# A change to a kernel

A Trainium2 kernel in raw Bass. Each change is traced through the code before it is run; then its result is given, and at the end why.

## The inputs

The reference program's inputs, by name, type and shape:

~~~text
x: float32 [16, 128, 256]
cond_2048: float32 [16, 256]
L0_cond_coupling: float32 [256, 256]
L0_cond_bias: float32 [256]
L0_ffn_W_router: float32 [8, 256]
L0_ffn_W_sgate: float32 [1, 256]
L0_ffn_Ws_gate_up: float32 [256, 1408]
L0_ffn_Ws_down: float32 [704, 256]
L0_ffn_We_gate_up: float32 [8, 256, 352]
L0_ffn_We_down: float32 [8, 176, 256]
~~~

## The kernel

This version passes the check below.

~~~python
import math
import numpy as np
from contextlib import ExitStack
import concourse.bass as bass
from concourse import mybir
F32 = mybir.dt.float32
F16 = mybir.dt.float16
BF16 = mybir.dt.bfloat16
U32 = mybir.dt.uint32
ALU = mybir.AluOpType
ACT = mybir.ActivationFunctionType
AX = mybir.AxisListType
P = 128
B, T, N = 16, 128, 256
KC = N // P
CB = KC * B
STEPS = 8
BLOCKS = T // STEPS
TOK = STEPS * B
STAGES = 4 * STEPS
E, I_MOE, I_SH = 8, 176, 704
F = E * I_MOE + I_SH
TILES = -(-F // P)
FP = TILES * P
GROUP = 4
GROUPS = -(-TILES // GROUP)
DT, EPSILON, ALPHA, BETA, CLAMP = 0.01, 0.08, 0.7, 0.8, 20.0
C = [0.5 * DT, 0.5 * DT, DT, DT / 6.0]
SHIFT = ALPHA / BETA
A1 = C[0] * EPSILON
PB = A1 * BETA
PG = A1 * C[0]
W3 = 11184811 / 2.0 ** 25
W1 = 1.0 - 2.0 * W3
P_IN_Q = [1.0 - PB, 2.0 * (1.0 - PB + PB ** 2), (1.0 - 2.0 * PB + 2.0 * PB ** 2 - 2.0 * PB ** 3) / 3.0]
P_NEXT = 1.0 - PB / 3.0 * (6.0 - 6.0 * PB + 4.0 * PB ** 2 - 2.0 * PB ** 3)
Q_NEXT = [PG / 3.0 * x for x in (1.0 - 2.0 * PB + 2.0 * PB ** 2 - 2.0 * PB ** 3, 2.0 - 2.0 * PB + 2.0 * PB ** 2,
                                 2.0 - 2.0 * PB, 1.0)]
R2_Q1 = 1.0 - PG
R3_Q1 = 1.0 + 2.0 * PB * PG
R3_Q2 = -2.0 * PG
R4_Q1 = -W3 - 2.0 * PB ** 2 * PG / 3.0
R4_Q2 = W3 + 2.0 * PB * PG / 3.0
R4_Q3 = 2.0 * W3 - 2.0 * PG / 3.0
assert np.float32(R3_Q1) == 1.0
SQUARE = [math.sqrt(c / 3.0) for c in C]
LINEAR = [C[0] + 1.0, C[1], C[2], C[3] + W1]
P_LOW, P_HIGH = C[0] * (-CLAMP - SHIFT), C[0] * (CLAMP - SHIFT)
UP_AT = list(range(2, 19))
SILU_AT = [s + 1 for s in UP_AT]
HIDE_AT = [s + 2 for s in UP_AT]
SPREAD_AT = [12, 15, 19, 23, 27]
COPY_AT = [SPREAD_AT[j // GROUP] + 1 + (j % GROUP) // 2 for j in range(TILES)]
WEIGH_AT = list(range(13, 30))
DOWN_AT = [19, 19, 20, 20, 21, 21, 22, 22, 23, 24, 25, 26, 27, 28, 29, 30, 31]
assert len(UP_AT) == len(DOWN_AT) == len(WEIGH_AT) == TILES and len(SPREAD_AT) == GROUPS
assert all(w >= max(s, c) and d > w for w, s, c, d in zip(WEIGH_AT, HIDE_AT, COPY_AT, DOWN_AT))
WARM = [6, 10, 1, 1, 1, 1, 1, 1, 1, 1, 1, 1, 0, 1, 1, 0, 1, 1, 1, 0, 0, 0, 0, 2, 5, 5, 5, 2, 5, 5, 5, 5]
DRIVES = (C[0], C[2], C[3])
ROUTE_OPS = 7
ROUTE_AT = {1: (0, 1), 2: (2,), 4: (3,), 5: (4,), 6: (5,), 7: (6,)}
FINISH_AT = [2, 3]
def program(nc, x, cond, coupling, bias, w_up, w_down, w_route, identity, spread, iota, e_base, out):
    ctx = ExitStack()
    with ctx:
        def sb(name, shape, dt=F32):
            return ctx.enter_context(nc.sbuf_tensor(name, shape, dt))
        def pb(name):
            return ctx.enter_context(nc.psum_tensor(name, [P, 512], F32))
        def sem(name):
            return ctx.enter_context(nc.semaphore(name))
        xs = sb("xs", [P, T, KC, B])
        cf = sb("cf", [P, KC, N])
        bias_s = sb("bias_s", [P, KC])
        wf = sb("wf", [P, KC, 2, F])
        wd = sb("wd", [P, TILES, N])
        wr = sb("wr", [P, KC, E + 1])
        ident = sb("ident", [P, P])
        ident_b = sb("ident_b", [P, P], BF16)
        sel = sb("sel", [96, FP], BF16)
        iota_s = sb("iota_s", [P, E])
        e_s = sb("e_s", [P, E])
        ones = sb("ones", [P, P])
        c16 = sb("c16", [P, 2, KC, N], F16)
        w16 = sb("w16", [P, 2, KC, 2, FP], F16)
        drive = sb("drive", [P, T, 3, KC, B])
        bias_c = sb("bias_c", [P, 3, KC])
        most = sb("most", [P, 2])
        most1 = sb("most1", [1, 2])
        ebits = sb("ebits", [P, 2], U32)
        scale = sb("scale", [P, 2])
        unscale = sb("unscale", [P, 2])
        c_un = sb("c_un", [P, 4])
        q_trace = sb("q_trace", [P, KC, STEPS, B])
        q_raw = sb("q_raw", [P, KC, B])
        q_in = [None] + [sb(f"q{k}", [P, KC, B]) for k in (2, 3, 4)]
        p_first = sb("p_first", [P, KC, B])
        p_now = sb("p_now", [P, KC, B])
        p_sum = sb("p_sum", [P, KC, B])
        th_hi = sb("th_hi", [P, KC, B], F16)
        th_lo = sb("th_lo", [P, KC, B], F16)
        th = sb("th", [P, KC, B])
        square = sb("square", [P, KC, B])
        cubic = sb("cubic", [P, KC, B])
        force = sb("force", [P, KC, B])
        p_factor = sb("p_factor", [P, 4, KC * B])
        p_part = sb("p_part", [P, 4, KC * B])
        rest = [sb(f"rest{k}", [P, KC, B]) for k in (1, 2, 3, 4)]
        base = sb("base", [P, 3, KC * B])
        base3 = sb("base3", [P, KC, B])
        q1_part = sb("q1_part", [P, KC, B])
        base4 = sb("base4", [P, KC, B])
        q2_part = sb("q2_part", [P, KC, B])
        base42 = sb("base42", [P, KC, B])
        q_hi = sb("q_hi", [P, KC, TOK], F16)
        q_lo = sb("q_lo", [P, KC, TOK], F16)
        logit = sb("logit", [P, E + 1])
        top = sb("top", [P, 1])
        shifted = sb("shifted", [P, E])
        expo = sb("expo", [P, E])
        best = sb("best", [P, 8])
        which = sb("which", [P, 8], U32)
        which_f = sb("which_f", [P, 2])
        total = sb("total", [P, 1])
        share = sb("share", [P, 1])
        prob = sb("prob", [P, 2])
        first = sb("first", [P, E])
        second = sb("second", [P, E])
        gate_t = sb("gate_t", [P, 1])
        comb = sb("comb", [P, E + 1])
        comb_r = sb("comb_r", [P, E + 1])
        comb3 = sb("comb3", [P, 3, 32], BF16)
        comb_t = sb("comb_t", [96, TOK], BF16)
        comb_s = sb("comb_s", [P, TILES, TOK])
        act_s = sb("act_s", [P, 4, TOK])
        hidden = sb("hidden", [P, TILES, TOK])
        out_s = sb("out_s", [P, KC, TOK])
        coup_ps = pb("coup_ps")
        route_ps = pb("route_ps")
        up_ps = [pb(f"up_ps{i}") for i in range(4)]
        down_ps = pb("down_ps")
        warm_ps = pb("warm_ps")
        comb_tp = route_ps[0:96, 64:128].bitcast(BF16)
        in_core = sem("in_core")
        in_const = sem("in_const")
        in_x = sem("in_x")
        in_w = sem("in_w")
        in_wd = sem("in_wd")
        setup_v = sem("setup_v")
        setup_t = sem("setup_t")
        setup_a = sem("setup_a")
        zeroed = sem("zeroed")
        q_ready = sem("q_ready")
        q_clipped = sem("q_clipped")
        hi_ready = sem("hi_ready")
        tanh_ready = sem("tanh_ready")
        squared = sem("squared")
        lo_ready = sem("lo_ready")
        coupled = sem("coupled")
        cubed = sem("cubed")
        forced = sem("forced")
        rested = sem("rested")
        p_summed = sem("p_summed")
        p_clipped = sem("p_clipped")
        rest1_ready = sem("rest1_ready")
        p_parted = sem("p_parted")
        based = sem("based")
        based_q = sem("based_q")
        parted = sem("parted")
        q_split = sem("q_split")
        logits_ready = sem("logits_ready")
        routed = sem("routed")
        exp_ready = sem("exp_ready")
        gate_ready = sem("gate_ready")
        prob_ready = sem("prob_ready")
        turned = sem("turned")
        turned_copied = sem("turned_copied")
        spread_ready = sem("spread_ready")
        comb_copied = sem("comb_copied")
        up_ready = sem("up_ready")
        silu_ready = sem("silu_ready")
        hidden_ready = sem("hidden_ready")
        weighed = sem("weighed")
        down_ready = sem("down_ready")
        out_ready = sem("out_ready")
        stored = sem("stored")
        SETUP_V = 21
        PARTS = 6
        BASE_Q = 5
        block = ctx.enter_context(nc.Block())
        def q0_of(i):
            return q_trace[:, :, (i - 1) % STEPS, :]
        def blocks(block_of):
            for b in range(BLOCKS):
                block_of(b, b - 1 if b else None)
        @block.sync
        def _(sync):
            sync.dma_start(cf[:], coupling).then_inc(in_core, 16)
            sync.dma_start(q_trace[:, :, STEPS - 1, :], cond).then_inc(in_core, 16)
            sync.dma_start(q_raw[:], cond).then_inc(in_core, 16)
            sync.dma_start(p_first[:], cond).then_inc(in_core, 16)
            sync.dma_start(bias_s[:], bias).then_inc(in_core, 16)
            sync.dma_start(ident[:], identity).then_inc(in_const, 16)
            sync.dma_start(xs[:], x).then_inc(in_x, 16)
            sync.dma_start(wf[:], w_up).then_inc(in_w, 16)
            sync.dma_start(wr[:], w_route).then_inc(in_const, 16)
            sync.dma_start(sel[:], spread).then_inc(in_const, 16)
            sync.dma_start(iota_s[:], iota).then_inc(in_const, 16)
            sync.dma_start(e_s[:], e_base).then_inc(in_const, 16)
            sync.dma_start(wd[:, 0:TILES - 1, :], w_down[0:(TILES - 1) * P, :].rearrange(
                "(j p) n -> p j n", p=P)).then_inc(in_wd, 16)
            sync.dma_start(wd[0:F % P, TILES - 1, :], w_down[(TILES - 1) * P:F, :]).then_inc(in_wd, 16)
            def store(f):
                sync.wait_ge(out_ready, KC * (f + 1))
                sync.dma_start(out[:, :, bass.ts(f, TOK)], out_s[:]).then_inc(stored, 16)
            for f in range(BLOCKS):
                store(f)
            sync.wait_ge(stored, 16 * BLOCKS)
        @block.scalar
        def _(act):
            act.wait_ge(zeroed, 1)
            nc.scalar.activation(gate_t[:], gate_t[:], ACT.Silu)
            act.wait_ge(in_core, 5 * 16)
            for d, c in enumerate(DRIVES):
                nc.scalar.activation(bias_c[:, d, :], bias_s[:], ACT.Copy, bias=-c * SHIFT, scale=c
                                     ).then_inc(setup_a, 1)
            act.wait_ge(setup_a, 3)
            act.wait_ge(in_x, 16)
            for m in range(KC):
                for d, c in enumerate(DRIVES):
                    nc.scalar.activation(drive[:, :, d, m, :], xs[:, :, m, :], ACT.Identity,
                                         bias=bias_c[:, d, m:m + 1], scale=c).then_inc(setup_a, 1)
            def tanh(b, st):
                if st % 4:
                    q = q_in[st % 4]
                else:
                    q = q_raw
                if isinstance(b, int) and b == 0 and st == 0:
                    act.wait_ge(in_core, 5 * 16)
                else:
                    act.wait_ge(q_ready, b * STAGES + st)
                nc.scalar.activation(th_hi[:], q[:], ACT.Tanh).then_inc(hi_ready, 1)
                nc.scalar.activation(th[:], q[:], ACT.Tanh).then_inc(tanh_ready, 1)
                if st % 4 == 0:
                    t = (b * STAGES + st) // 4
                    if t:
                        act.wait_ge(q_clipped, t)
                    q = q0_of(st // 4)
                else:
                    q = q[:]
                nc.scalar.activation(square[:], q, ACT.Square, scale=SQUARE[st % 4]).then_inc(squared, 1)
            def ffn(f, st):
                if st == 0:
                    act.wait_ge(q_clipped, (f + 1) * STEPS)
                    if not (isinstance(f, int) and f == 0):
                        act.wait_ge(up_ready, f * TILES)
                    nc.scalar.copy(q_hi[:], q_trace[:].rearrange("p m t b -> p m (t b)")).then_inc(q_split, 1)
                if st == 2:
                    act.wait_ge(routed, f * ROUTE_OPS + 1)
                    nc.scalar.activation(gate_t[:], logit[:, E:E + 1], ACT.Tanh, scale=0.5).then_inc(gate_ready, 1)
                if st == 5:
                    act.wait_ge(routed, f * ROUTE_OPS + 5)
                    nc.scalar.mul(prob[:], best[:, 0:2], share[:, 0:1]).then_inc(prob_ready, 1)
                if st in (8, 9):
                    act.wait_ge(parted, f * PARTS + (2, 4)[st - 8])
                    if st == 8:
                        nc.scalar.copy(comb3[:, 0, 0:E + 1], comb[:]).then_inc(parted, 1)
                    else:
                        nc.scalar.copy(comb3[:, 1, 0:E + 1], comb_r[:]).then_inc(parted, 1)
                if st == SPREAD_AT[0] - 1:
                    act.wait_ge(turned, f + 1)
                    nc.scalar.copy(comb_t[:], comb_tp).then_inc(turned_copied, 1)
                for j in range(TILES):
                    if SILU_AT[j] == st:
                        act.wait_ge(up_ready, f * TILES + j + 1)
                        if not (isinstance(f, int) and f * TILES + j < 4):
                            act.wait_ge(hidden_ready, f * TILES + j - 3)
                        nc.scalar.activation(act_s[:, j % 4, :], up_ps[j % 4][:, 0:TOK], ACT.Silu,
                                             scale=unscale[:, 1:2]).then_inc(silu_ready, 1)
                    if COPY_AT[j] == st:
                        act.wait_ge(spread_ready, f * GROUPS + j // GROUP + 1)
                        if not (isinstance(f, int) and f == 0):
                            act.wait_ge(weighed, f * TILES + j - TILES + 1)
                        nc.scalar.copy(comb_s[:, j, :], route_ps[:, (j % GROUP) * TOK:(j % GROUP + 1) * TOK]
                                       ).then_inc(comb_copied, 1)
            def one_block(b, f):
                for st in range(STAGES):
                    tanh(b, st)
                    if f is not None:
                        if isinstance(f, int) and st == 0:
                            act.wait_ge(setup_v, SETUP_V)
                        ffn(f, st)
            blocks(one_block)
            for st in range(STAGES):
                ffn(BLOCKS - 1, st)
        @block.tensor
        def _(pe):
            def largest(n, col):
                pe.wait_ge(setup_v, n)
                nc.tensor.matmul(route_ps[0:1, 0:P], most[:, col:col + 1], ident[:], start=True,
                                 stop=True).then_inc(setup_t, 1)
                pe.wait_ge(setup_v, n + 1)
                nc.tensor.matmul(route_ps[:, 0:1], ones[0:1, :], most1[0:1, col:col + 1], start=True,
                                 stop=True).then_inc(setup_t, 1)
            pe.wait_ge(in_const, 5 * 16)
            largest(1, 0)
            largest(10, 1)
            def couple(b, st):
                pe.wait_ge(hi_ready, b * STAGES + st + 1)
                if isinstance(b, int) and b == 0 and st == 0:
                    pe.wait_ge(setup_v, 9)
                for part in range(2):
                    for m in range(KC):
                        for k in range(KC):
                            nc.tensor.matmul(coup_ps[:, m * B:(m + 1) * B], c16[:, part, k, m * P:(m + 1) * P],
                                             th_hi[:, k, :], start=part == m == k == 0, stop=False,
                                             skip_group_check=True)
                pe.wait_ge(lo_ready, b * STAGES + st + 1)
                for m in range(KC):
                    for k in range(KC):
                        last = nc.tensor.matmul(coup_ps[:, m * B:(m + 1) * B], c16[:, 0, k, m * P:(m + 1) * P],
                                                th_lo[:, k, :], start=False, stop=True, skip_group_check=True)
                last.then_inc(coupled, 1)
            def ffn(f, st):
                first_block = isinstance(f, int) and f == 0
                if st == 0:
                    pe.wait_ge(q_clipped, (f + 1) * STEPS)
                    if not first_block:
                        pe.wait_ge(comb_copied, f * TILES)
                    for k in range(KC):
                        last = nc.tensor.matmul(route_ps[:, 0:E + 1], q_trace[:, k, :, :], wr[:, k, :],
                                                start=k == 0, stop=k == KC - 1)
                    last.then_inc(logits_ready, 1)
                if st == SPREAD_AT[0] - 2:
                    pe.wait_ge(parted, (f + 1) * PARTS)
                    nc.tensor.transpose(comb_tp, comb3[:].rearrange("p a b -> p (a b)"), ident_b[:]
                                        ).then_inc(turned, 1)
                for g in range(GROUPS):
                    if SPREAD_AT[g] == st:
                        if g == 0:
                            pe.wait_ge(turned_copied, f + 1)
                        else:
                            pe.wait_ge(comb_copied, f * TILES + g * GROUP)
                        tiles = range(g * GROUP, min(TILES, (g + 1) * GROUP))
                        for j in tiles:
                            last = nc.tensor.matmul(route_ps[:, (j % GROUP) * TOK:(j % GROUP + 1) * TOK],
                                                    sel[:, j * P:(j + 1) * P], comb_t[:], start=True, stop=True)
                        last.then_inc(spread_ready, 1)
                for j in range(TILES):
                    if UP_AT[j] == st:
                        if j == 0:
                            pe.wait_ge(q_split, 2 * (f + 1))
                        if not (isinstance(f, int) and f * TILES + j < 4):
                            pe.wait_ge(hidden_ready, f * TILES + j - 3)
                        for h in range(2):
                            n = 0
                            for k in range(KC):
                                for part, q in ((0, q_hi), (0, q_lo), (1, q_hi)):
                                    last = nc.tensor.matmul(
                                        up_ps[j % 4][:, h * TOK:(h + 1) * TOK],
                                        w16[:, part, k, h, j * P:(j + 1) * P], q[:, k, :],
                                        start=n == 0, stop=n == 3 * KC - 1)
                                    n += 1
                        last.then_inc(up_ready, 1)
                for j in range(TILES):
                    if DOWN_AT[j] == st:
                        pe.wait_ge(weighed, f * TILES + j + 1)
                        if j == 0 and not first_block:
                            pe.wait_ge(out_ready, KC * f)
                        for m in range(KC):
                            last = nc.tensor.matmul(down_ps[:, m * TOK:(m + 1) * TOK],
                                                    wd[:, j, m * P:(m + 1) * P], hidden[:, j, :],
                                                    start=j == m == 0, stop=j == TILES - 1,
                                                    skip_group_check=True)
                        last.then_inc(down_ready, 1)
            def one_block(b, f):
                for st in range(STAGES):
                    couple(b, st)
                    if f is not None:
                        if isinstance(f, int) and st == 0:
                            pe.wait_ge(in_wd, 2 * 16)
                            pe.wait_ge(setup_v, SETUP_V)
                        ffn(f, st)
                        for _ in range(WARM[st]):
                            nc.tensor.matmul(warm_ps[:, 0:P], c16[:, 0, 0, 0:P], c16[:, 0, 0, 0:P],
                                             start=True, stop=True)
            blocks(one_block)
            for st in range(STAGES):
                ffn(BLOCKS - 1, st)
        @block.vector
        def _(dve):
            done = [0]
            def step(ins):
                done[0] += 1
                ins.then_inc(setup_v, 1)
                dve.wait_ge(setup_v, done[0])
            nc.vector.memset(gate_t[:], 0.0).then_inc(zeroed, 1)
            nc.vector.memset(ones[:], 1.0)
            for x, factor in enumerate((*P_IN_Q, P_NEXT)):
                nc.vector.memset(p_factor[:, x, :], factor)
            nc.vector.memset(comb3[:], 0.0)
            nc.vector.memset(w16[:, :, :, :, F:FP], 0.0)
            nc.vector.memset(wd[(F % P):P, TILES - 1, :], 0.0)
            def power(n, col, source, axis):
                step(nc.vector.tensor_reduce(most[:, col:col + 1], source, axis, ALU.max,
                                             apply_absolute_value=True))
                dve.wait_ge(setup_t, n + 1)
                step(nc.vector.reduce_max(most1[0:1, col:col + 1], route_ps[0:1, 0:P], AX.X))
                dve.wait_ge(setup_t, n + 2)
                e = ebits[:, col:col + 1]
                step(nc.vector.tensor_copy(most[:, col:col + 1], route_ps[:, 0:1]))
                step(nc.vector.tensor_scalar(e, most[:, col:col + 1].bitcast(U32), 0x7F800000, None,
                                             ALU.bitwise_and))
                step(nc.vector.tensor_scalar(e, e, float(15 << 23), None, ALU.max))
                step(nc.vector.tensor_scalar(scale[:, col:col + 1].bitcast(U32), e, -1.0, float(268 << 23),
                                             ALU.mult, ALU.add))
                step(nc.vector.tensor_scalar(unscale[:, col:col + 1].bitcast(U32), e, float(-(14 << 23)), None,
                                             ALU.add))
            dve.wait_ge(in_core, 5 * 16)
            power(0, 0, cf[:], AX.XY)
            step(nc.vector.tensor_scalar(c16[:, 0], cf[:], scale[:, 0:1], None, ALU.mult))
            step(nc.vector.scalar_tensor_tensor(c16[:, 1], cf[:], scale[:, 0:1], c16[:, 0], ALU.mult,
                                                ALU.subtract))
            dve.wait_ge(in_w, 16)
            w_flat = wf[:].rearrange("p k h f -> p (k h f)")
            power(2, 1, w_flat, AX.X)
            w_hi = w16[:, 0].rearrange("p k h f -> p (k h) f")[:, :, 0:F]
            w_lo = w16[:, 1].rearrange("p k h f -> p (k h) f")[:, :, 0:F]
            w_in = wf[:].rearrange("p k h f -> p (k h) f")
            step(nc.vector.tensor_scalar(w_hi, w_in, scale[:, 1:2], None, ALU.mult))
            step(nc.vector.scalar_tensor_tensor(w_lo, w_in, scale[:, 1:2], w_hi, ALU.mult, ALU.subtract))
            dve.wait_ge(in_const, 5 * 16)
            step(nc.vector.tensor_copy(ident_b[:], ident[:]))
            for k in (0, 2, 3):
                last = nc.vector.tensor_scalar(c_un[:, k:k + 1], unscale[:, 0:1], C[k], None, ALU.mult)
            step(last)
            step(nc.vector.tensor_scalar(p_now[:], p_first[:], SHIFT, C[0], ALU.subtract, ALU.mult))
            assert done[0] == SETUP_V
            def scan_stage(b, st, slot):
                i, k = st // 4, st % 4
                n = b * STAGES + st
                t = b * STEPS + i
                q = q_in[k][:] if k else q0_of(i)
                if k == 0 and t:
                    dve.wait_ge(q_ready, n)
                    nc.vector.tensor_scalar(q, q_raw[:], CLAMP, -CLAMP, ALU.min, ALU.max).then_inc(q_clipped, 1)
                slot()
                if k == 0 and t:
                    dve.wait_ge(q_clipped, t)
                elif k:
                    dve.wait_ge(q_ready, n)
                if k == 0:
                    dve.wait_ge(p_parted, t + 1)
                    nc.vector.scalar_tensor_tensor(p_sum[:], q, Q_NEXT[0], p_part[:, 3, :].rearrange(
                        "p (m b) -> p m b", m=KC), ALU.mult, ALU.add).then_inc(p_summed, 1)
                    dve.wait_ge(based, t + 1)
                    nc.vector.scalar_tensor_tensor(rest[1][:], q, R2_Q1, base[:, 0, :].rearrange(
                        "p (m b) -> p m b", m=KC), ALU.mult, ALU.add).then_inc(rested, 1)
                else:
                    dve.wait_ge(p_summed, t * 4 + k)
                    nc.vector.scalar_tensor_tensor(p_sum[:], q, Q_NEXT[k], p_sum[:], ALU.mult, ALU.add
                                                   ).then_inc(p_summed, 1)
                if k == 1:
                    dve.wait_ge(based_q, t * BASE_Q + 1)
                    nc.vector.scalar_tensor_tensor(rest[2][:], q, R3_Q2, base3[:], ALU.mult, ALU.add
                                                   ).then_inc(rested, 1)
                if k == 2:
                    dve.wait_ge(based_q, t * BASE_Q + 5)
                    nc.vector.scalar_tensor_tensor(rest[3][:], q, R4_Q3, base42[:], ALU.mult, ALU.add
                                                   ).then_inc(rested, 1)
                dve.wait_ge(tanh_ready, n + 1)
                nc.vector.tensor_tensor(th_lo[:], th[:], th_hi[:], ALU.subtract).then_inc(lo_ready, 1)
                dve.wait_ge(squared, n + 1)
                nc.vector.scalar_tensor_tensor(cubic[:], square[:], LINEAR[k], q, ALU.subtract, ALU.mult
                                               ).then_inc(cubed, 1)
                if k:
                    dve.wait_ge(rested, t * 3 + k)
                else:
                    dve.wait_ge(rest1_ready, t + 1)
                dve.wait_ge(cubed, n + 1)
                nc.vector.tensor_tensor(force[:], rest[k][:], cubic[:], ALU.subtract).then_inc(forced, 1)
                dve.wait_ge(forced, n + 1)
                dve.wait_ge(coupled, n + 1)
                nc.vector.scalar_tensor_tensor(
                    q_raw[:] if k == 3 else q_in[k + 1][:], coup_ps[:, 0:CB].rearrange("p (m b) -> p m b", m=KC),
                    c_un[:, (0, 0, 2, 3)[k]:(0, 0, 2, 3)[k] + 1], force[:], ALU.mult, ALU.add
                ).then_inc(q_ready, 1)
            def route(f, r):
                if r:
                    dve.wait_ge(routed, f * ROUTE_OPS + r)
                if r == 0:
                    dve.wait_ge(logits_ready, f + 1)
                    op = nc.vector.tensor_copy(logit[:], route_ps[:, 0:E + 1])
                elif r == 1:
                    op = nc.vector.reduce_max(top[:], logit[:, 0:E], AX.X)
                elif r == 2:
                    op = nc.vector.tensor_scalar(shifted[:], logit[:, 0:E], top[:, 0:1], None, ALU.subtract)
                elif r == 3:
                    dve.wait_ge(exp_ready, f + 1)
                    nc.vector.reduce_sum(total[:], expo[:], AX.X)
                    op = nc.vector.max(best[:], expo[:])
                elif r == 4:
                    nc.vector.reciprocal(share[:], total[:])
                    op = nc.vector.max_index(which[:], best[:], expo[:])
                elif r == 5:
                    op = nc.vector.tensor_copy(which_f[:], which[:, 0:2])
                else:
                    dve.wait_ge(prob_ready, f + 1)
                    for rank, one_hot in enumerate((first, second)):
                        op = nc.vector.tensor_scalar(one_hot[:], iota_s[:], which_f[:, rank:rank + 1],
                                                     prob[:, rank:rank + 1], ALU.is_equal, ALU.mult)
                op.then_inc(routed, 1)
            def finish_chunk(f, m):
                dve.wait_ge(down_ready, TILES * (f + 1))
                if not (isinstance(f, int) and f == 0):
                    dve.wait_ge(stored, 16 * f)
                nc.vector.tensor_tensor(
                    out_s[:, m, :].rearrange("p (t b) -> p t b", t=STEPS),
                    down_ps[:, m * TOK:(m + 1) * TOK].rearrange("p (t b) -> p t b", t=STEPS),
                    xs[:, bass.ts(f, STEPS), m, :], ALU.add).then_inc(out_ready, 1)
            def ffn(f, st):
                for r in ROUTE_AT.get(st, ()):
                    route(f, r)
                for j in range(TILES):
                    if HIDE_AT[j] == st:
                        dve.wait_ge(silu_ready, f * TILES + j + 1)
                        if f:
                            dve.wait_ge(down_ready, f * TILES + j - TILES + 1)
                        nc.vector.scalar_tensor_tensor(hidden[:, j, :], act_s[:, j % 4, :], unscale[:, 1:2],
                                                       up_ps[j % 4][:, TOK:2 * TOK], ALU.mult, ALU.mult
                                                       ).then_inc(hidden_ready, 1)
                if f and st in FINISH_AT:
                    finish_chunk(f - 1, FINISH_AT.index(st))
            def one_block(b, f):
                for st in range(STAGES):
                    def slot(st=st):
                        if f is not None:
                            ffn(f, st)
                    scan_stage(b, st, slot)
            blocks(one_block)
            dve.wait_ge(q_ready, BLOCKS * STAGES)
            nc.vector.tensor_scalar(q_trace[:, :, STEPS - 1, :], q_raw[:], CLAMP, -CLAMP, ALU.min, ALU.max
                                    ).then_inc(q_clipped, 1)
            for st in range(STAGES):
                ffn(BLOCKS - 1, st)
            for m in range(KC):
                finish_chunk(BLOCKS - 1, m)
        @block.gpsimd
        def _(pool):
            pool.wait_ge(setup_v, SETUP_V)
            pool.wait_ge(in_core, 5 * 16)
            pool.wait_ge(setup_a, 3 + 3 * KC)
            def from_p(t):
                if t:
                    pool.wait_ge(p_summed, 4 * t)
                    nc.gpsimd.tensor_scalar(p_now[:], p_sum[:], P_HIGH, P_LOW, ALU.min, ALU.max
                                            ).then_inc(p_clipped, 1)
                    pool.wait_ge(p_clipped, t)
                nc.gpsimd.tensor_tensor(rest[0][:], drive[:, t, 0], p_now[:], ALU.subtract).then_inc(rest1_ready, 1)
                nc.gpsimd.tensor_tensor(p_part[:], p_factor[:], p_now[:].rearrange("p m b -> p (m b)").unsqueeze(1)
                                        .to_broadcast([P, 4, CB]), ALU.mult).then_inc(p_parted, 1)
                pool.wait_ge(p_parted, t + 1)
                nc.gpsimd.tensor_tensor(base[:], drive[:, t].rearrange("p d m b -> p d (m b)"), p_part[:, 0:3, :],
                                        ALU.subtract).then_inc(based, 1)
            def scan_stage(b, st):
                i, k = st // 4, st % 4
                n = b * STAGES + st
                t = b * STEPS + i
                done = t * BASE_Q
                if k == 0:
                    if t:
                        pool.wait_ge(q_clipped, t)
                    pool.wait_ge(based, t + 1)
                    nc.gpsimd.tensor_tensor(base3[:].rearrange("p m b -> p (m b)"), base[:, 1, :],
                                            q0_of(i), ALU.add).then_inc(based_q, 1)
                    nc.gpsimd.tensor_scalar(q1_part[:], q0_of(i), R4_Q1, None, ALU.mult).then_inc(based_q, 1)
                    pool.wait_ge(based_q, done + 2)
                    nc.gpsimd.tensor_tensor(base4[:].rearrange("p m b -> p (m b)"), base[:, 2, :],
                                            q1_part[:].rearrange("p m b -> p (m b)"), ALU.add).then_inc(based_q, 1)
                elif k == 1:
                    pool.wait_ge(q_ready, n)
                    nc.gpsimd.tensor_scalar(q2_part[:], q_in[1][:], R4_Q2, None, ALU.mult).then_inc(based_q, 1)
                    pool.wait_ge(based_q, done + 4)
                    nc.gpsimd.tensor_tensor(base42[:], base4[:], q2_part[:], ALU.add).then_inc(based_q, 1)
                elif k == 3 and t + 1 < T:
                    from_p(t + 1)
            def ffn(f, st):
                if st == 0:
                    pool.wait_ge(q_split, 2 * f + 1)
                    nc.gpsimd.tensor_tensor(q_lo[:], q_trace[:].rearrange("p m t b -> p m (t b)"), q_hi[:],
                                            ALU.subtract).then_inc(q_split, 1)
                if st == 1:
                    pool.wait_ge(routed, f * ROUTE_OPS + 3)
                    nc.gpsimd.tensor_tensor(expo[:], e_s[:], shifted[:], ALU.pow).then_inc(exp_ready, 1)
                if st == 7:
                    pool.wait_ge(routed, (f + 1) * ROUTE_OPS)
                    pool.wait_ge(gate_ready, f + 1)
                    nc.gpsimd.tensor_tensor(comb[:, 0:E], first[:], second[:], ALU.add).then_inc(parted, 1)
                    nc.gpsimd.tensor_scalar(comb[:, E:E + 1], gate_t[:], 0.5, 0.5, ALU.mult, ALU.add
                                            ).then_inc(parted, 1)
                if st == 8:
                    pool.wait_ge(parted, f * PARTS + 3)
                    nc.gpsimd.tensor_tensor(comb_r[:], comb[:], comb3[:, 0, 0:E + 1], ALU.subtract
                                            ).then_inc(parted, 1)
                if st == 9:
                    pool.wait_ge(parted, f * PARTS + 5)
                    nc.gpsimd.tensor_tensor(comb3[:, 2, 0:E + 1], comb_r[:], comb3[:, 1, 0:E + 1],
                                            ALU.subtract).then_inc(parted, 1)
                for j in range(TILES):
                    if WEIGH_AT[j] == st:
                        pool.wait_ge(hidden_ready, f * TILES + j + 1)
                        pool.wait_ge(comb_copied, f * TILES + j + 1)
                        nc.gpsimd.tensor_tensor(hidden[:, j, :], hidden[:, j, :], comb_s[:, j, :], ALU.mult
                                                ).then_inc(weighed, 1)
            def one_block(b, f):
                for st in range(STAGES):
                    scan_stage(b, st)
                    if f is not None:
                        ffn(f, st)
            from_p(0)
            blocks(one_block)
            for st in range(STAGES):
                ffn(BLOCKS - 1, st)
def kernel(x, cond_2048, L0_cond_coupling, L0_cond_bias, L0_ffn_W_router, L0_ffn_W_sgate,
           L0_ffn_Ws_gate_up, L0_ffn_Ws_down, L0_ffn_We_gate_up, L0_ffn_We_down):
    import ml_dtypes
    import numpy as np
    import concourse.bacc as bacc
    from concourse.bass_utils import run_bass_kernel_spmd
    def features_first(w):
        w = np.asarray(w)
        return np.ascontiguousarray(w.reshape(KC, P, *w.shape[1:]).swapaxes(0, 1))
    up = np.asarray(L0_ffn_We_gate_up)
    shared = np.asarray(L0_ffn_Ws_gate_up)
    halves = [np.concatenate([up[:, :, h * I_MOE:(h + 1) * I_MOE].transpose(1, 0, 2).reshape(N, E * I_MOE),
                              shared[:, h * I_SH:(h + 1) * I_SH]], axis=1) for h in range(2)]
    down = np.concatenate([np.asarray(L0_ffn_We_down).reshape(E * I_MOE, N), np.asarray(L0_ffn_Ws_down)])
    spread = np.zeros((96, FP), ml_dtypes.bfloat16)
    for part in range(3):
        for e in range(E):
            spread[32 * part + e, e * I_MOE:(e + 1) * I_MOE] = 1
        spread[32 * part + E, E * I_MOE:F] = 1
    arrays = {
        "x": np.ascontiguousarray(np.asarray(x).reshape(B, T, KC, P).transpose(3, 1, 2, 0)),
        "cond": features_first(np.asarray(cond_2048).T),
        "coupling": features_first(np.asarray(L0_cond_coupling).T),
        "bias": features_first(L0_cond_bias),
        "w_up": features_first(np.stack(halves, axis=1)),
        "w_down": down,
        "w_route": features_first(np.concatenate([np.asarray(L0_ffn_W_router), np.asarray(L0_ffn_W_sgate)]).T),
        "identity": np.eye(P, dtype=np.float32),
        "spread": spread,
        "iota": np.tile(np.arange(E, dtype=np.float32), (P, 1)),
        "e_base": np.full((P, E), np.e, np.float32),
    }
    nc = bacc.Bacc("TRN2", target_bir_lowering=False, num_devices=1)
    args = {n: nc.dram_tensor(f"in_{n}", a.shape, mybir.dt.from_np(a.dtype), kind="ExternalInput").ap()
            for n, a in arrays.items()}
    out = nc.dram_tensor("out_0", (P, KC, T * B), F32, kind="ExternalOutput").ap()
    program(nc, **args, out=out)
    r = run_bass_kernel_spmd(nc, [{f"in_{n}": a for n, a in arrays.items()}], core_ids=[0])
    got = r.results[0]["out_0"]
    return np.ascontiguousarray(got.reshape(P, KC, T, B).transpose(3, 2, 1, 0).reshape(B, T, N))
~~~

## The check

Each version is built for the chip and then run in the instruction-level simulator with its race detector on. The run must end, and the outputs must be finite and agree with the reference within bounds. A version can fail by a data race, a semaphore race, a deadlock, NaN or inf, wrong values, a read of memory that it has not written, or a refusal by the build. The simulator fills memory that was never written with NaN and refuses most reads of bytes that still belong to an earlier tile.

## Change 1, to the kernel above

~~~diff
--- before.py
+++ after.py
@@ -46,16 +46,17 @@
 SQUARE = [math.sqrt(c / 3.0) for c in C]
 LINEAR = [C[0] + 1.0, C[1], C[2], C[3] + W1]
 P_LOW, P_HIGH = C[0] * (-CLAMP - SHIFT), C[0] * (CLAMP - SHIFT)
-UP_AT = list(range(2, 19))
+UP_AT = [st for st in range(3, 25) if st % 4 != 2]
 SILU_AT = [s + 1 for s in UP_AT]
 HIDE_AT = [s + 2 for s in UP_AT]
 SPREAD_AT = [12, 15, 19, 23, 27]
 COPY_AT = [SPREAD_AT[j // GROUP] + 1 + (j % GROUP) // 2 for j in range(TILES)]
 WEIGH_AT = list(range(13, 30))
-DOWN_AT = [19, 19, 20, 20, 21, 21, 22, 22, 23, 24, 25, 26, 27, 28, 29, 30, 31]
+DOWN_AT = [14, 18, 18, 22, 22, 25, 26, 26, 27, 27, 28, 28, 29, 29, 30, 30, 31]
 assert len(UP_AT) == len(DOWN_AT) == len(WEIGH_AT) == TILES and len(SPREAD_AT) == GROUPS
 assert all(w >= max(s, c) and d > w for w, s, c, d in zip(WEIGH_AT, HIDE_AT, COPY_AT, DOWN_AT))
-WARM = [6, 10, 1, 1, 1, 1, 1, 1, 1, 1, 1, 1, 0, 1, 1, 0, 1, 1, 1, 0, 0, 0, 0, 2, 5, 5, 5, 2, 5, 5, 5, 5]
+WARM = [6, 10, 11] + [max(0, 13 - 12 * UP_AT.count(st) - 8 * DOWN_AT.count(st) - 5 * SPREAD_AT.count(st))
+                      for st in range(3, STAGES)]
 DRIVES = (C[0], C[2], C[3])
 ROUTE_OPS = 7
 ROUTE_AT = {1: (0, 1), 2: (2,), 4: (3,), 5: (4,), 6: (5,), 7: (6,)}
@@ -108,9 +109,7 @@
         rest = [sb(f"rest{k}", [P, KC, B]) for k in (1, 2, 3, 4)]
         base = sb("base", [P, 3, KC * B])
         base3 = sb("base3", [P, KC, B])
-        q1_part = sb("q1_part", [P, KC, B])
         base4 = sb("base4", [P, KC, B])
-        q2_part = sb("q2_part", [P, KC, B])
         base42 = sb("base42", [P, KC, B])
         q_hi = sb("q_hi", [P, KC, TOK], F16)
         q_lo = sb("q_lo", [P, KC, TOK], F16)
@@ -186,7 +185,7 @@
         stored = sem("stored")
         SETUP_V = 21
         PARTS = 6
-        BASE_Q = 5
+        BASE_Q = 3
         block = ctx.enter_context(nc.Block())
         def q0_of(i):
             return q_trace[:, :, (i - 1) % STEPS, :]
@@ -436,6 +435,11 @@
             step(last)
             step(nc.vector.tensor_scalar(p_now[:], p_first[:], SHIFT, C[0], ALU.subtract, ALU.mult))
             assert done[0] == SETUP_V
+            dve.wait_ge(setup_a, 3 + 3 * KC)
+            def parts_of_p():
+                nc.vector.tensor_tensor(p_part[:], p_factor[:], p_now[:].rearrange("p m b -> p (m b)").unsqueeze(1)
+                                        .to_broadcast([P, 4, CB]), ALU.mult).then_inc(p_parted, 1)
+            parts_of_p()
             def scan_stage(b, st, slot):
                 i, k = st // 4, st % 4
                 n = b * STAGES + st
@@ -443,42 +447,79 @@
                 q = q_in[k][:] if k else q0_of(i)
                 if k == 0 and t:
                     dve.wait_ge(q_ready, n)
+                    if i == 1 and b:
+                        dve.wait_ge(q_split, 2 * b)
                     nc.vector.tensor_scalar(q, q_raw[:], CLAMP, -CLAMP, ALU.min, ALU.max).then_inc(q_clipped, 1)
+                if k == 0:
+                    if t:
+                        dve.wait_ge(p_clipped, t)
+                    nc.vector.tensor_tensor(rest[0][:], drive[:, t, 0], p_now[:], ALU.subtract
+                                            ).then_inc(rest1_ready, 1)
                 slot()
+                if k == 3:
+                    dve.wait_ge(q_ready, n)
+                    dve.wait_ge(p_summed, t * 4 + 3)
+                    nc.vector.scalar_tensor_tensor(p_sum[:], q, Q_NEXT[3], p_sum[:], ALU.mult, ALU.add
+                                                   ).then_inc(p_summed, 1)
+                dve.wait_ge(tanh_ready, n + 1)
+                nc.vector.tensor_tensor(th_lo[:], th[:], th_hi[:], ALU.subtract).then_inc(lo_ready, 1)
                 if k == 0 and t:
                     dve.wait_ge(q_clipped, t)
                 elif k:
                     dve.wait_ge(q_ready, n)
                 if k == 0:
                     dve.wait_ge(p_parted, t + 1)
-                    nc.vector.scalar_tensor_tensor(p_sum[:], q, Q_NEXT[0], p_part[:, 3, :].rearrange(
-                        "p (m b) -> p m b", m=KC), ALU.mult, ALU.add).then_inc(p_summed, 1)
-                    dve.wait_ge(based, t + 1)
-                    nc.vector.scalar_tensor_tensor(rest[1][:], q, R2_Q1, base[:, 0, :].rearrange(
-                        "p (m b) -> p m b", m=KC), ALU.mult, ALU.add).then_inc(rested, 1)
+                    nc.vector.tensor_tensor(base[:], drive[:, t].rearrange("p d m b -> p d (m b)"),
+                                            p_part[:, 0:3, :], ALU.subtract).then_inc(based, 1)
+                elif k == 1:
+                    dve.wait_ge(p_summed, t * 4 + 1)
+                    nc.vector.scalar_tensor_tensor(p_sum[:], q, Q_NEXT[1], p_sum[:], ALU.mult, ALU.add
+                                                   ).then_inc(p_summed, 1)
+                elif k == 2:
+                    dve.wait_ge(based_q, t * BASE_Q + 1)
+                    nc.vector.scalar_tensor_tensor(rest[2][:], q_in[1][:], R3_Q2, base3[:], ALU.mult, ALU.add
+                                                   ).then_inc(rested, 1)
                 else:
-                    dve.wait_ge(p_summed, t * 4 + k)
-                    nc.vector.scalar_tensor_tensor(p_sum[:], q, Q_NEXT[k], p_sum[:], ALU.mult, ALU.add
-                                                   ).then_inc(p_summed, 1)
-                if k == 1:
-                    dve.wait_ge(based_q, t * BASE_Q + 1)
-                    nc.vector.scalar_tensor_tensor(rest[2][:], q, R3_Q2, base3[:], ALU.mult, ALU.add
+                    dve.wait_ge(based_q, t * BASE_Q + 3)
+                    nc.vector.scalar_tensor_tensor(rest[3][:], q_in[2][:], R4_Q3, base42[:], ALU.mult, ALU.add
                                                    ).then_inc(rested, 1)
-                if k == 2:
-                    dve.wait_ge(based_q, t * BASE_Q + 5)
-                    nc.vector.scalar_tensor_tensor(rest[3][:], q, R4_Q3, base42[:], ALU.mult, ALU.add
-                                                   ).then_inc(rested, 1)
-                dve.wait_ge(tanh_ready, n + 1)
-                nc.vector.tensor_tensor(th_lo[:], th[:], th_hi[:], ALU.subtract).then_inc(lo_ready, 1)
                 dve.wait_ge(squared, n + 1)
                 nc.vector.scalar_tensor_tensor(cubic[:], square[:], LINEAR[k], q, ALU.subtract, ALU.mult
                                                ).then_inc(cubed, 1)
+                if k == 0:
+                    nc.vector.scalar_tensor_tensor(p_sum[:], q, Q_NEXT[0], p_part[:, 3, :].rearrange(
+                        "p (m b) -> p m b", m=KC), ALU.mult, ALU.add).then_inc(p_summed, 1)
+                elif k == 1:
+                    nc.vector.tensor_tensor(base3[:].rearrange("p m b -> p (m b)"), base[:, 1, :],
+                                            q0_of(i), ALU.add).then_inc(based_q, 1)
+                elif k == 2:
+                    dve.wait_ge(p_summed, t * 4 + 2)
+                    nc.vector.scalar_tensor_tensor(p_sum[:], q, Q_NEXT[2], p_sum[:], ALU.mult, ALU.add
+                                                   ).then_inc(p_summed, 1)
+                else:
+                    dve.wait_ge(p_summed, t * 4 + 4)
+                    nc.vector.tensor_scalar(p_now[:], p_sum[:], P_HIGH, P_LOW, ALU.min, ALU.max
+                                            ).then_inc(p_clipped, 1)
                 if k:
                     dve.wait_ge(rested, t * 3 + k)
                 else:
                     dve.wait_ge(rest1_ready, t + 1)
                 dve.wait_ge(cubed, n + 1)
                 nc.vector.tensor_tensor(force[:], rest[k][:], cubic[:], ALU.subtract).then_inc(forced, 1)
+                if k == 0:
+                    dve.wait_ge(based, t + 1)
+                    nc.vector.scalar_tensor_tensor(rest[1][:], q, R2_Q1, base[:, 0, :].rearrange(
+                        "p (m b) -> p m b", m=KC), ALU.mult, ALU.add).then_inc(rested, 1)
+                elif k == 1:
+                    nc.vector.scalar_tensor_tensor(base4[:], q0_of(i), R4_Q1, base[:, 2, :].rearrange(
+                        "p (m b) -> p m b", m=KC), ALU.mult, ALU.add).then_inc(based_q, 1)
+                elif k == 2:
+                    dve.wait_ge(based_q, t * BASE_Q + 2)
+                    nc.vector.scalar_tensor_tensor(base42[:], q_in[1][:], R4_Q2, base4[:], ALU.mult, ALU.add
+                                                   ).then_inc(based_q, 1)
+                elif t + 1 < T:
+                    dve.wait_ge(p_clipped, t + 1)
+                    parts_of_p()
                 dve.wait_ge(forced, n + 1)
                 dve.wait_ge(coupled, n + 1)
                 nc.vector.scalar_tensor_tensor(
@@ -548,42 +589,6 @@
         @block.gpsimd
         def _(pool):
             pool.wait_ge(setup_v, SETUP_V)
-            pool.wait_ge(in_core, 5 * 16)
-            pool.wait_ge(setup_a, 3 + 3 * KC)
-            def from_p(t):
-                if t:
-                    pool.wait_ge(p_summed, 4 * t)
-                    nc.gpsimd.tensor_scalar(p_now[:], p_sum[:], P_HIGH, P_LOW, ALU.min, ALU.max
-                                            ).then_inc(p_clipped, 1)
-                    pool.wait_ge(p_clipped, t)
-                nc.gpsimd.tensor_tensor(rest[0][:], drive[:, t, 0], p_now[:], ALU.subtract).then_inc(rest1_ready, 1)
-                nc.gpsimd.tensor_tensor(p_part[:], p_factor[:], p_now[:].rearrange("p m b -> p (m b)").unsqueeze(1)
-                                        .to_broadcast([P, 4, CB]), ALU.mult).then_inc(p_parted, 1)
-                pool.wait_ge(p_parted, t + 1)
-                nc.gpsimd.tensor_tensor(base[:], drive[:, t].rearrange("p d m b -> p d (m b)"), p_part[:, 0:3, :],
-                                        ALU.subtract).then_inc(based, 1)
-            def scan_stage(b, st):
-                i, k = st // 4, st % 4
-                n = b * STAGES + st
-                t = b * STEPS + i
-                done = t * BASE_Q
-                if k == 0:
-                    if t:
-                        pool.wait_ge(q_clipped, t)
-                    pool.wait_ge(based, t + 1)
-                    nc.gpsimd.tensor_tensor(base3[:].rearrange("p m b -> p (m b)"), base[:, 1, :],
-                                            q0_of(i), ALU.add).then_inc(based_q, 1)
-                    nc.gpsimd.tensor_scalar(q1_part[:], q0_of(i), R4_Q1, None, ALU.mult).then_inc(based_q, 1)
-                    pool.wait_ge(based_q, done + 2)
-                    nc.gpsimd.tensor_tensor(base4[:].rearrange("p m b -> p (m b)"), base[:, 2, :],
-                                            q1_part[:].rearrange("p m b -> p (m b)"), ALU.add).then_inc(based_q, 1)
-                elif k == 1:
-                    pool.wait_ge(q_ready, n)
-                    nc.gpsimd.tensor_scalar(q2_part[:], q_in[1][:], R4_Q2, None, ALU.mult).then_inc(based_q, 1)
-                    pool.wait_ge(based_q, done + 4)
-                    nc.gpsimd.tensor_tensor(base42[:], base4[:], q2_part[:], ALU.add).then_inc(based_q, 1)
-                elif k == 3 and t + 1 < T:
-                    from_p(t + 1)
             def ffn(f, st):
                 if st == 0:
                     pool.wait_ge(q_split, 2 * f + 1)
@@ -614,10 +619,8 @@
                                                 ).then_inc(weighed, 1)
             def one_block(b, f):
                 for st in range(STAGES):
-                    scan_stage(b, st)
                     if f is not None:
                         ffn(f, st)
-            from_p(0)
             blocks(one_block)
             for st in range(STAGES):
                 ffn(BLOCKS - 1, st)
~~~

### Trace

1. Hunks in order.
 - `UP_AT`, `DOWN_AT` and `WARM` change. These move work on `up_ps0..3`, `down_ps` and `warm_ps`, and `SILU_AT` and `HIDE_AT` follow.
 - `q1_part` and `q2_part` are removed.
 - `BASE_Q` goes from 5 to 3.
 - DVE gains `wait_ge(setup_a, 9)` and `parts_of_p()`, which writes `p_part` and increments `p_parted`.
 - DVE `scan_stage` gains a `q_split` wait and takes over the ops on `rest[0]`, `base`, `base3`, `base4`, `base42` and `p_now`. It reorders `th_lo`, `p_sum` and `rest[1..3]`.
 - Pool loses `from_p`, `scan_stage` and the waits on `in_core`, `setup_a`, `p_summed`, `p_clipped`, `p_parted`, `based`, `q_clipped`, `q_ready` and `based_q`.

2. Schedule lists. `UP_AT` = 3,4,5,7,8,9,11,12,13,15,16,17,19,20,21,23,24, which is 17 entries. `HIDE_AT` = 5,6,7,9,10,11,13,14,15,17,18,19,21,22,23,25,26. `COPY_AT` = 13,13,14,14,16,16,17,17,20,20,21,21,24,24,25,25,28. `WEIGH_AT[j]` = 13+j: 13≥13, 15≥14, 17≥16, 21≥20, 25≥24, 29≥28. `DOWN_AT` has 17 entries, with 14>13, 18>15, 22>17, 25>18, 26>20, 27>22, 28>24, 29>26, 30>28 and 31>29. Both asserts hold. `WARM` is 3+29 = 32 non-negative integers.

3. Does the new schedule deadlock? DVE's slot at stage s needs silu from ACT stage s-1 and up from PE stage s-2. PE stage s-2 needs `lo_ready` of stage s-2, issued earlier on DVE. PE down at d needs Pool weigh at w<d, which needs DVE hide ≤w and ACT copy ≤w. For j=0, down is at 14, weigh at 13, and copy at 13 after the spread at PE 12. For j=16: down 31, weigh 29, copy 28, hide 26. Each of these arrows points to an earlier stage or to an earlier item of the same stage, so they form no cycle.

4. Reuse of `up_ps[j % 4]` across blocks: tile 16 of the old block and tile 0 of the new one share `up_ps0`, yet PE's wait at j=0 is only `hidden_ready >= 17f-3`. Is tile 16's hide, now at stage 26, ordered? PE's down for j=16 at stage 31 waits `weighed >= 17(f'+1)`, and Pool's last weigh waited for `hidden_ready` of all 17 tiles. PE then comes to the new tile 0, so the read is over. `act_s[0]` follows through `up_ready`. Tiles 1, 2 and 3 need old tiles 13, 14 and 15, which 17f-2, 17f-1 and 17f cover.

5. `down_ps`: at stage 14, j=0 waits `out_ready >= KC*f`; the finishes stand at stages 2 and 3. DVE's hide waits `down_ready`, whose previous-block values all came by stage 31. Only one start clears that bank per block (`start=j == m == 0`), as the first matmul there. The Trainium skill's PSUM page gives just that as one of two idioms that work when groups share a bank × quadrant on disjoint columns.

6. Setup. `parts_of_p` reads `p_factor`, whose memsets carry no increment. DVE is strict FIFO, and 21 `step` ops each waited on `setup_v` behind them, so the memsets are complete. `p_now` is the last `step`. `drive` is read after `setup_a >= 9`, which counts 3+6 ACT ops. ACT needs only `zeroed` and DMAs, so this wait ends.

7. DVE same-engine hazards matter: the Trainium skill's Vector engine page says DRAIN does not make a read-after-write safe. For t=0, k=0: `rest[0]` reads a waited `p_now`; `base` follows `p_parted >= 1`; `p_sum` reads `p_part` under that same wait. `force` waits `rest1_ready >= 1` and `cubed`. `rest[1]` waits `based >= 1`.
 At k=1, `p_sum` waits `p_summed >= 1`. `base3` and `base4` read `base`, already waited, and `based_q` becomes 1, then 2. `force` waits `rested >= 1`.
 At k=2, `rest[2]` waits `based_q >= 1`, `p_sum` waits `p_summed >= 2`, `base42` waits `based_q >= 2`, and `force` waits `rested >= 2`.
 At k=3, `p_sum` waits `q_ready` and `p_summed >= 3`, `rest[3]` waits `based_q >= 3`, `p_now` waits `p_summed >= 4`, `force` waits `rested >= 3`, and `parts_of_p` waits `p_clipped >= 1`.

8. Middle trip t=50. `p_summed` is 200 on entry and waits ask for 201, 202, 203, 204. `based_q` is 150 and waits ask for 151, 152, 153. `rested` is 150 and waits ask for 151, 152, 153. `p_parted` stands at 51 from t=49's k=3. Last trip t=127: `p_clipped` reaches 128, and the `t + 1 < T` test skips the unused part product. No wait asks for more.

9. Overwrites. `p_now` at k=3: its readers `parts_of_p` and `rest[0]` were waited by `p_parted >= t+1` and `rest1_ready >= t+1`. `p_part`: its readers are closed by `based >= t+1` and `p_summed >= 4t+1`. `base`: closed by `rested >= 3t+1` and `based_q` 3t+1 and 3t+2. `q_in[1]` is now read later, by `rest[2]` and `base42` at k=2. The waits `rested >= 3t+2` and `based_q >= 3t+3` precede its next write. `q_in[2]` is read by `rest[3]`, closed by `rested >= 3t+3`. `base42` has the same closing wait.

10. Could `q_trace` be overwritten under Pool's `q_lo` read, given that Pool's scan waits are gone? Slot 0 is written at stage 4 of block b. `if i == 1 and b: dve.wait_ge(q_split, 2 * b)` covers the ACT and Pool reads of f=b-1. PE's router read is covered by `logits_ready >= b` in route 0 at stage 1. Slot 7, written at i=0, was last read by f=b-2, waited one block earlier. The next increment of `q_split` needs a later `q_clipped`, so the wait has one meaning.

11. `th_lo` moved up: it waits `tanh_ready`, and its old content was consumed before `coupled >= n`, waited at the end of the last stage. ACT overwrites `th` only after `q_ready`, which follows `coupled`, which follows `lo_ready`. `q_raw` is clipped before `q_clipped >= t` and its tanh reader is waited.

12. Pool without its scan. `q_lo` is overwritten after `q_split >= 2f+1`, whose ACT copy waited `up_ready >= 17f`. `expo` waits `routed >= 7f+3`, behind the old reads on DVE. `comb3[:, 2]` follows Pool's last weigh, which needed copies made after `turned`. ACT's `gate_t` write waits on route 0, hence on logits, hence on old copies made after Pool's `parted`. All stay ordered.

13. Operands. The `base3` op mixes [P,32] and [P,2,16] views exactly as the Pool `tensor_tensor` did; both hold 32 elements. The fused `base4` and `base42` use matching 3-D shapes. All are fp32 in SBUF from partition 0. Algebra: q0·R4_Q1 + base2, then + q2·R4_Q2, then + q3·R4_Q3, as before except for rounding.

14. Weighing: no count, order or shape fault was found. The riskiest new access is the DVE clip into `q_trace` slot 0 against Pool's `q_lo` read, closed by `dve.wait_ge(q_split, 2 * b)`. Remaining risk is the mixed-shape `base3` operand on DVE. The forecast is a pass.

Verdict before the run: it passes the check (chance of passing: 91 in 100).

### Result

The version passed the check. It also gave the right result on a Trainium2 chip.

## Why change 1 passed

A near version failed with a data race:

~~~text
RaceCondition: Single-core race (core 0)
WRITE(q_trace) without proper synchronization with prior op READ(q_trace) which is Pool instruction #6, but this WRITE is only synchronized with Pool instructions through #4.
Prior Instruction I-27851 :  PL TensorTensor wait:S[q_split]>=1 out=[dt.float16@q_lo_set:[[256, 128], [1, 256]]] in=[dt.float32@q_trace_set:[[256, 128], [1, 256]], dt.float16@q_hi_set:[[256, 128], [1, 256]]] op=AluOpType.subtract  update:S[q_split]++1
[cut]
~~~

From that version to this one:

~~~diff
--- before.py
+++ after.py
@@ -448,4 +448,6 @@
                 if k == 0 and t:
                     dve.wait_ge(q_ready, n)
+                    if i == 1 and b:
+                        dve.wait_ge(q_split, 2 * b)
                     nc.vector.tensor_scalar(q, q_raw[:], CLAMP, -CLAMP, ALU.min, ALU.max).then_inc(q_clipped, 1)
                 if k == 0:
~~~

The easiest place to break is `q_trace` slot 0. At `i == 1` DVE clips into `q0_of(1)`, which is slot 0, while Pool may still be computing `q_lo` for `f = b - 1` from the whole of `q_trace`.

In the passing kernel, Pool's own scan work ordered the two. Its stage 1 ops come after `q_lo` on Pool, and DVE at `k == 2` waited `based_q` to `t * BASE_Q + 5` before the clip of stage 4. The change moves that work to DVE, so `based_q` no longer says anything about Pool. The `exp_ready` wait sits in `slot()` of stage 4, after the clip, so it comes too late.

`dve.wait_ge(q_split, 2 * b)` closes this. ACT's copy and Pool's `q_lo` add one each per block, and the next increment needs a later `q_clipped`. Later slots follow the same wait.

The near version lacks only that wait and its `if`. Its message names WRITE(q_trace) against Pool's READ, a TensorTensor subtract with `wait:S[q_split]>=1`, so `f = 0`. The writer's instruction is not printed; it is likely the clip at `b = 1`, `i = 1`. The rule, that a cross-engine overwrite needs a wait that covers the read, comes from the message and the code.

The trace in hindsight. The forecast was right. Step 10 decided it: it quoted the `q_split` wait, placed the hazard at slot 0 in stage 4, and covered slot 7 and the other readers. Its account matches the near version's message.

Step 6 is false in "ACT needs only `zeroed` and DMAs": ACT also has `act.wait_ge(setup_a, 3)` before the drive ops. Its own three `bias_c` ops meet that wait, so the conclusion that DVE's wait ends stands.

The result settles step 14's doubt about the mixed-shape `base3` operand on DVE: it builds and gives right values, on the chip too. No step rested on left-out lines.

To carry over. When work moves off an engine, list the waits on that engine's semaphores that go with it, and check that each buffer it still reads, here `q_trace` by Pool, is overwritten only after a wait that covers that read.
